# A change to a kernel

A Trainium2 kernel in raw Bass. Each change is traced through the code before it is run; then its result is given, and at the end why.

## The inputs

The reference program's inputs, by name, type and shape:

~~~text
x: float32 [4, 1024, 1024]
ctx_512: float32 [4, 1024, 256]
L0_xattn_W_k: float32 [256, 256]
L0_xattn_b_k: float32 [256]
L0_xattn_ln_gamma: float32 [1024]
L0_xattn_ln_beta: float32 [1024]
L0_ffn_gate_w: float32 [1024, 8]
L0_ffn_w1: float32 [8, 1024, 3584]
L0_ffn_w2: float32 [8, 3584, 1024]
L0_ffn_w3: float32 [8, 1024, 3584]
~~~

## The kernel

This version passes the check below. Parts that the changes do not touch are left out, as marked.

~~~python
import concourse.bass as bass
from concourse import mybir
from contextlib import ExitStack
F32 = mybir.dt.float32
F32R = mybir.dt.float32r
I32 = mybir.dt.int32
U32 = mybir.dt.uint32
ALU = mybir.AluOpType
ACT = mybir.ActivationFunctionType
AX = mybir.AxisListType
P = 128
BATCH, SEQ, D = 4, 1024, 1024
CD = 256
E, M = 8, 3584
T = BATCH * SEQ
KT = D // P
MT = M // P
BANK = 512
UNIT = 4
UNITS = SEQ // (UNIT * P)
BT = SEQ // P
LIST = T
NOROW = T
SB = 3
PADROW = E * LIST
TAB = PADROW + 2 * BT * P
SLOTS = (2 * T // P + E + 2 * E) // SB
META = 32
assert SLOTS < META
LN_EPS, SIM_EPS = 1e-5, 1e-6
SIM_SCALE = 1024 ** -0.5
class Chain:
    def __init__(self, eng, sem, base, per_pass):
        self.eng, self.sem, self.base, self.n, self.per_pass = eng, sem, base, 0, per_pass
    def __call__(self, ins):
        self.n += 1
        ins.then_inc(self.sem, 1)
        self.eng.wait_ge(self.sem, self.base + self.n)
    def close(self):
        assert self.n == self.per_pass, (self.n, self.per_pass)
def attend_and_route(nc, x, ctx_in, W_k, b_k, gamma, beta, gate_w, x1_out, x2_rows, table, meta):
    with ExitStack() as st:
        def sb(name, shape, dt=F32):
            return st.enter_context(nc.sbuf_tensor(name, shape, dt))
        def sem(name):
            return st.enter_context(nc.semaphore(name))
# ... lines 47 to 57 left out
        before = sb("before", [P, P])
# ... lines 59 to 102 left out
        ebase = sb("ebase", [P, E])
# ... lines 104 to 106 left out
        c8 = sb("c8", [P, 12, E])
        i8 = sb("i8", [P, 2, E], I32)
        sidx = sb("sidx", [1, META, E], I32)
        sl = sb("sl", [1, 8, META, E])
        metaf = sb("metaf", [1, 4, META])
        ring = st.enter_context(nc.psum_tensor("ring", [P, 2, BANK], F32))
        simp = st.enter_context(nc.psum_tensor("simp", [P, 2, D], F32))
        rout = st.enter_context(nc.psum_tensor("rout", [P, BANK], F32))
# ... lines 115 to 146 left out
        s_dv = sem("s_dv")
# ... lines 148 to 154 left out
        def _(sp):
            def load_x(tile, u):
                sp.dma_start(xin[:, u, :, :], xr[bass.ds(tile, UNIT)].rearrange("t p d -> p t d")
                             ).then_inc(s_xin[u], 16)
            def load_ctx(b):
                sp.dma_start(ctxt[:, :, :], ctxr[bass.ds(b, 1)].rearrange("b p t c -> p (b t) c")
                             ).then_inc(s_ctx, 16)
            sp.dma_start(wk_in[:, :, :], W_k.rearrange("(a p) c -> p a c", p=P)).then_inc(s_const, 16)
            load_ctx(0)
            load_x(0, 0)
            sp.dma_start(bk_row[:, :], b_k.rearrange("(a n) -> a n", a=1)).then_inc(s_const, 16)
            sp.dma_start(gam[:, :], gamma.partition_broadcast(P)).then_inc(s_const, 16)
            sp.dma_start(bet[:, :], beta.partition_broadcast(P)).then_inc(s_const, 16)
            sp.dma_start(gw[:, :, :], gate_w.rearrange("(k p) e -> p k e", p=P)).then_inc(s_const, 16)
            load_x(UNIT, 1)
            def body(b, last):
                if not last:
                    sp.wait_ge(s_ev, b * RING_B + RING_PRE)
                    load_ctx(b + 1)
                for what, t in BODY[last]:
                    if what == "x1":
                        sp.wait_ge(s_x1, b * BT + t + 1)
                        sp.dma_start(outr[bass.ds(b * BT + t, 1)].rearrange("t p d -> (t p) d"),
                                     x1[:, t % 2, :]).then_inc(s_st[t % 2], 16)
                        if t % UNIT == UNIT - 1 and not last:
                            load_x(b * BT + t - (UNIT - 1) + BT, t // UNIT)
                    elif what == "x2":
                        sp.wait_ge(s_x2, b * BT + t + 1)
                        sp.dma_start(x2r[bass.ds(b * BT + t, 1)].rearrange("t p d -> (t p) d"),
                                     x2[:, t % 2, :]).then_inc(s_st[t % 2], 16)
            with sp.Fori(0, BATCH - 1) as b:
                body(b, False)
            body(BATCH - 1, True)
            for i in range(2):
                sp.wait_ge(s_st[i], BATCH * BT // 2 * 32 + 32)
# ... lines 190 to 244 left out
            def body(b, last):
                step = Chain(pool, s_pq, b * POOL_STEPS + POOL_PRE, POOL_STEPS - (POOL_PRE if last else 0))
                sets = 0
                for what, t in BODY[last]:
                    rstd(step, b, what, t)
                    if what in ("x1", "x2") and sets < 2 * BT:
                        scatter(sets)
                        sets += 1
                assert sets == 2 * BT
                step.close()
                pool.wait_ge(s_rec, b + 1)
                nc.gpsimd.tensor_tensor(rowid[:, :], rowid[:, :], seqs[:, :], ALU.add).then_inc(s_row, 1)
# ... lines 257 to 269 left out
            def turn(n, g0, source):
                pe.wait_ge(s_ev, g0 + n - 1)
                for j, a in enumerate(source):
                    mm = pe.transpose(ring[:, n % 2, j * P:(j + 1) * P], a, ident[:, :])
                mm.then_inc(s_ring, 1)
# ... lines 275 to 340 left out
            def body(b, last):
                n = 0
                for what, t in BODY[last]:
                    n = stage(b, b * RING_B + RING_PRE, n, what, t, AFTER[last])
                pe.wait_ge(s_both, b + 1)
                pe.matmul(rkp[:, :, :], before[:, :], both[:, :, :], start=True, stop=False)
                for q in range(BT):
                    mm = pe.matmul(rkp[:, q + 1:BT + 1, :], onesm[:, :],
                                   both[:, q:q + 1, :].to_broadcast([P, BT - q, E]), start=False, stop=(q == BT - 1))
                mm.then_inc(s_rk, 1)
# ... lines 351 to 365 left out
            def put(g0, n, out, in_):
                act.wait_ge(s_ring, g0 + n + 1)
                nc.scalar.activation(out, in_, ACT.Copy).then_inc(s_ev, 1)
                return n + 1
# ... lines 370 to 398 left out
            def body(b, last):
                n = 0
                for what, t in BODY[last]:
                    n = stage(b, b * RING_B + RING_PRE, n, what, t)
                act.wait_ge(s_lgr, b + 1)
                nc.scalar.activation(pr[:, :, :], lg[:, :, :], ACT.Exp).then_inc(s_pe, 1)
# ... lines 405 to 414 left out
        def _(dve):
            V = nc.vector
# ... lines 417 to 476 left out
            def route(step, b):
                def wide(a):
                    return a.unsqueeze(2).to_broadcast([P, BT, E])
                def pref_b():
                    return preff[:, :].unsqueeze(1).to_broadcast([P, BT, E])
                dve.wait_ge(s_lg, b * BT + BT)
                step(V.tensor_reduce(m1[:, :], lgp, AX.X, ALU.max))
                V.tensor_tensor(lg[:, :, :], lgp, wide(m1[:, :]), ALU.subtract).then_inc(s_lgr, 1)
                dve.wait_ge(s_pe, b + 1)
                step(V.tensor_reduce(msum[:, :], pr[:, :, :], AX.X, ALU.add))
# ... lines 487 to 497 left out
                choose(m2[:, :], oh2[:, :, :])
                V.tensor_tensor(both[:, 0:BT, :], oh1[:, :, :], oh2[:, :, :], ALU.add).then_inc(s_both, 1)
                step(V.tensor_tensor(msum[:, :], m1[:, :], m2[:, :], ALU.add))
                step(V.reciprocal(mk[:, :], msum[:, :]))
# ... lines 502 to 513 left out
            for what, t in PROLOGUE:
                stage(None, 0, what, t, AFTER_PRE.get(("turn1", t - 2)))
            def body(b, last):
                step = Chain(dve, s_dv, b * DV_STEPS, DV_STEPS)
                for what, t in BODY[last]:
                    turned = AFTER[last].get(("turn1", t - 2), 0)
                    stage(step, b, what, t, b * RING_B + RING_PRE + turned)
                route(step, b)
                step.close()
            with dve.Fori(0, BATCH - 1) as b:
                body(b, False)
            body(BATCH - 1, True)
            step = Chain(dve, s_dv, BATCH * DV_STEPS, 38)
            cnt, has, blk, nsl, two, end, beg, th = (c8[:, i, :] for i in range(8))
            tmp, tm2 = c8[:, 8, :], c8[:, 9, :]
            step(V.tensor_tensor(cnt, lbase[:, :], ebase[:, :], ALU.subtract))
            step(V.tensor_scalar(has, cnt, 1.0, None, ALU.min))
# ... lines 531 to 536 left out
            step(V.tensor_scalar(i8[:, 1, :], i8[:, 0, :], 8, None, ALU.logical_shift_right))
            step(V.tensor_copy(nsl, i8[:, 1, :]))
            step(V.scalar_tensor_tensor(out=two, in0=nsl, scalar=3.0, in1=blk, op0=ALU.mult, op1=ALU.subtract))
            step(V.tensor_tensor(th, nsl, two, ALU.subtract))
            step(V.tensor_copy(tmp, nsl))
            step(V.tensor_copy(tm2[:, 0:1], tmp[:, 0:1]))
            step(V.tensor_tensor(tm2[:, 1:E], tmp[:, 1:E], tmp[:, 0:E - 1], ALU.add))
            step(V.tensor_copy(tmp[:, 0:2], tm2[:, 0:2]))
            step(V.tensor_tensor(tmp[:, 2:E], tm2[:, 2:E], tm2[:, 0:E - 2], ALU.add))
            step(V.tensor_copy(end[:, 0:4], tmp[:, 0:4]))
            step(V.tensor_tensor(end[:, 4:E], tmp[:, 4:E], tmp[:, 0:E - 4], ALU.add))
            step(V.tensor_tensor(beg, end, nsl, ALU.subtract))
            def by_slot(a):
                return a[0:1, :].unsqueeze(1).to_broadcast([1, META, E])
            s_i, mine, i_in, over, t_a, t_b = (sl[:, i, :, :] for i in range(6))
            step(V.tensor_copy(s_i, sidx[:, :, :]))
            step(V.tensor_tensor(t_a, s_i, by_slot(beg), ALU.is_ge))
            step(V.tensor_tensor(t_b, s_i, by_slot(end), ALU.is_lt))
            step(V.tensor_tensor(mine, t_a, t_b, ALU.mult))
            step(V.tensor_tensor(i_in, s_i, by_slot(beg), ALU.subtract))
            step(V.tensor_tensor(over, i_in, by_slot(th), ALU.subtract))
            step(V.tensor_scalar(t_a, over, 0.0, float(-P), ALU.max, ALU.mult))
            step(V.scalar_tensor_tensor(out=t_a, in0=i_in, scalar=float(SB * P), in1=t_a, op0=ALU.mult, op1=ALU.add))
            step(V.tensor_tensor(t_a, t_a, by_slot(ebase[:, :]), ALU.add))
            step(V.tensor_tensor(t_a, t_a, mine, ALU.mult))
            step(V.tensor_reduce(metaf[:, 1, :], t_a, AX.X, ALU.add))
            step(V.tensor_scalar(t_b, over, 0.0, None, ALU.is_ge))
            step(V.tensor_scalar(t_b, t_b, -1.0, float(SB), ALU.mult, ALU.add))
            step(V.tensor_tensor(t_b, t_b, mine, ALU.mult))
            step(V.tensor_reduce(metaf[:, 3, :], t_b, AX.X, ALU.add))
            step(V.tensor_tensor(t_a, mine, by_slot(eidf[:, :]), ALU.mult))
            step(V.tensor_reduce(metaf[:, 0, :], t_a, AX.X, ALU.add))
            is3, pl = sl[:, 6, :, 0], sl[:, 7, :, 0]
            V.tensor_scalar(is3, metaf[:, 3, :], float(SB), None, ALU.is_equal)
            step(V.tensor_scalar(pl, metaf[:, 1, :], float(2 * P - PADROW), None, ALU.add))
            V.tensor_tensor(pl, pl, is3, ALU.mult).then_inc(s_dv, 1)
            dve.wait_ge(s_dv, BATCH * DV_STEPS + 39)
            V.tensor_scalar(metaf[:, 2, :], pl, float(PADROW), None, ALU.add).then_inc(s_dv, 1)
            dve.wait_ge(s_dv, BATCH * DV_STEPS + 40)
            V.tensor_copy(meta[:, :, :], metaf[:, :, :]).then_inc(s_dv, 1)
            step.close()
UNIT_STEPS = [("scores", 0, 0), ("exp", 0, 0), ("sim", 0, 2), ("stats", 0, 2), ("x1", 0, 0), ("scores", 0, 1),
              ("exp", 0, 1), ("sim", 0, 3), ("xstats", 1, 0), ("x2", 0, 0), ("turn2", 0, 0), ("norm", 1, 0),
# ... lines 580 to 584 left out
              ("sim", 1, 1), ("stats", 1, 1), ("turn2", 0, 3), ("logits", 0, 3)]
def unit_order(u, last):
    next_batch = u == UNITS - 1
    return [(what, (u + later) * UNIT + r) for what, later, r in UNIT_STEPS
            if not (what in ("ctxT", "kvT", "kv") and not next_batch) and not (later and next_batch and last)]
def ring_after(steps):
    size = {"ctxT": 4, "kvT": 4, "kv": 4, "turn1": 2, "outA": 1, "outB": 1, "turn2": 2}
    n, after = 0, {}
    for step in steps:
        n += size.get(step[0], 0)
        after[step] = n
    return n, after
PROLOGUE = [("ctxT", 0), ("kvT", 0), ("xstats", 0), ("norm", 0), ("norm", 1),
            ("turn1", 0), ("turn1", 1), ("kv", 0), ("norm", 2), ("norm", 3), ("turn1", 2), ("turn1", 3), ("outA", 0), ("outB", 0), ("sim", 0), ("stats", 0), ("sim", 1), ("stats", 1)]
BODY = {last: [step for u in range(UNITS) for step in unit_order(u, last)] for last in (False, True)}
AFTER = {last: ring_after(BODY[last])[1] for last in (False, True)}
RING_PRE, AFTER_PRE = ring_after([("turn2", -1)] + PROLOGUE)
RING_B = ring_after(BODY[False])[0]
POOL_PRE = 3
POOL_STEPS = UNITS + 2 * BT
DV_STEPS = 2 * BT + 1 + 3 + 5 + 1 + 5 + 2 + 2 + 1 + 4 + 1
def experts(nc, w1, w3, w2, out, x2_rows, table, meta):
    STEP4 = MT // 4 - 1
    with ExitStack() as st:
        def sb(name, shape, dt=F32):
            return st.enter_context(nc.sbuf_tensor(name, shape, dt))
        def sem(name):
            return st.enter_context(nc.semaphore(name))
# ... lines 613 to 616 left out
        hi2 = [sb(f"hi2_{i}", [P, D], F32R) for i in range(2)]
        lo2 = [sb(f"lo2_{i}", [P, D], F32R) for i in range(2)]
# ... lines 619 to 623 left out
        hhi = [sb(f"hhi_{i}", [P, SB * P], F32R) for i in range(2)]
        hlo = [sb(f"hlo_{i}", [P, SB * P], F32R) for i in range(2)]
        y = sb("y", [P, SB, D])
        id_g = sb("id_g", [P, SB, 2], I32)
        id_s = sb("id_s", [P, SB, 2], I32)
        ident = sb("ident2", [P, P])
        ticks = sb("ticks", [P, 2])
        p1 = st.enter_context(nc.psum_tensor("p1", [P, BANK], F32))
        p3 = st.enter_context(nc.psum_tensor("p3", [P, BANK], F32))
        acc = st.enter_context(nc.psum_tensor("acc", [P, SB, D], F32))
        s_raw13 = [sem(f"s_raw13_{i}") for i in range(2)]
        s_raw2 = [sem(f"s_raw2_{i}") for i in range(2)]
        s_hi13 = sem("s_hi13")
        s_lo13 = sem("s_lo13")
        s_hi2 = sem("s_hi2")
        s_lo2 = sem("s_lo2")
        s_h1 = sem("s_h1")
        s_h3 = sem("s_h3")
        s_sil = sem("s_sil")
        s_hid = sem("s_hid")
        s_hhi = sem("s_hhi")
        s_hlo = sem("s_hlo")
# ... lines 646 to 649 left out
        s_ya = sem("s_ya")
        s_yd = sem("s_yd")
        s_idg = sem("s_idg")
        s_ids = sem("s_ids")
        s_xg = sem("s_xg")
        s_sc = sem("s_sc")
        s_id = sem("s_id")
        s_tick = sem("s_tick")
        out_rows = out.rearrange("b s d -> (b s) d")
        w1v = w1.rearrange("e (k p) m -> e p k m", p=P)
        w3v = w3.rearrange("e (k p) m -> e p k m", p=P)
        w2v = w2.rearrange("e (m p) d -> e p m d", p=P)
        block = st.enter_context(nc.Block())
        def slot_value(eng, row, s, most):
            return eng.value_load(meta[0:1, row, bass.ds(s, 1)], min_val=0, max_val=most)
        @block.sync
        def _(sp):
            def load(e, pair, parity, s):
                if not (isinstance(pair, int) and pair == 0 and isinstance(s, int)):
                    sp.wait_ge(s_lo13, s * MT + pair * 2 - 2)
                sp.dma_start(raw13[parity][:, 0], w1v[bass.ds(e, 1), :, :, bass.ds(pair * 2 * P, 2 * P)].rearrange(
                    "e p k m -> (e p) k m")).then_inc(s_raw13[parity], 16)
                sp.dma_start(raw13[parity][:, 1], w3v[bass.ds(e, 1), :, :, bass.ds(pair * 2 * P, 2 * P)].rearrange(
                    "e p k m -> (e p) k m")).then_inc(s_raw13[parity], 16)
                if not (isinstance(pair, int) and pair == 0 and isinstance(s, int)):
                    sp.wait_ge(s_lo2, s * MT + pair * 2 - 2)
                sp.dma_start(raw2[parity][:, :, :], w2v[bass.ds(e, 1), :, bass.ds(pair * 2, 2), :].rearrange(
                    "e p m d -> (e p) m d")).then_inc(s_raw2[parity], 16)
            e0 = slot_value(sp, 0, 0, E - 1)
            load(e0, 0, 0, 0)
            with sp.Fori(0, SLOTS) as s:
                nb = slot_value(sp, 3, s, SB)
                with sp.If(nb >= 2):
                    e = slot_value(sp, 0, s, E - 1)
                    with sp.Fori(0, MT // 4 - 1) as i:
                        load(e, i * 2 + 1, 1, s)
                        load(e, i * 2 + 2, 0, s)
                    load(e, MT // 2 - 1, 1, s)
                nxt = slot_value(sp, 3, s + 1, SB)
                with sp.If(nxt >= 2):
                    e = slot_value(sp, 0, s + 1, E - 1)
                    load(e, 0, 0, s + 1)
        @block.scalar
        def _(act):
            def split13(s, fills, par4):
                j, half = par4 // 2, par4 % 2
                act.wait_ge(s_raw13[j], (s * (MT // 4) + fills) * 32)
                nc.scalar.activation(hi13[par4 % 2][:, :, :, :].rearrange("p a k c -> p (a k) c"),
                                     raw13[j][:, :, :, half * P:(half + 1) * P].rearrange("p a k c -> p (a k) c"),
                                     ACT.Copy).then_inc(s_hi13, 1)
            def tile(s, base, q, quad, last):
                g = s * MT + base
                if not last:
                    act.wait_ge(s_h3, g + q)
                    split13(s, quad + (1 if q == 3 else 0), (q + 1) % 4)
                act.wait_ge(s_h1, g + q + 1)
                act.wait_ge(s_hid, g + q)
                nc.scalar.activation(sil[:, :], p1[:, 0:SB * P], ACT.Silu).then_inc(s_sil, 1)
                act.wait_ge(s_raw2[q // 2], (s * (MT // 4) + quad) * 16)
                nc.scalar.activation(hi2[q % 2][:, :], raw2[q // 2][:, q % 2, :], ACT.Copy).then_inc(s_hi2, 1)
                act.wait_ge(s_hid, g + q + 1)
                nc.scalar.activation(hhi[q % 2][:, :], hid[:, :], ACT.Copy).then_inc(s_hhi, 1)
            def rows_split(n):
                for q in range(2 * SB):
                    blk, k = q // 2, 4 * (q % 2)
                    act.wait_ge(s_t, n * (2 * SB) + q + 1)
                    nc.scalar.activation(xhi[:, k:k + 4, blk * P:(blk + 1) * P],
                                         (p1, p3)[q % 2][:, :].rearrange("p (k i) -> p k i", k=4),
                                         ACT.Copy).then_inc(s_thi, 1)
            rows_split(0)
            split13(0, 1, 0)
            with act.Fori(0, SLOTS) as s:
                nb = slot_value(act, 3, s, SB)
                nxt = slot_value(act, 3, s + 1, SB)
                with act.If(nb >= 2):
                    with act.Fori(0, STEP4) as i:
                        for q in range(4):
                            tile(s, i * 4, q, i + 1, False)
                    for q in range(4):
                        tile(s, STEP4 * 4, q, STEP4 + 1, q == 3)
                    rows_split(s + 1)
                with act.If(nxt >= 2):
                    split13(s + 1, 1, 0)
                with act.If(nb >= 2):
                    act.wait_ge(s_ids, s * 32 + 32)
                    act.wait_ge(s_out, s + 1)
                    act.wait_ge(s_sc, s * (SB * 16))
                    for j in range(SB):
                        last = nc.scalar.activation(y[:, j, 0:BANK], acc[:, j, 0:BANK], ACT.Copy,
                                                    scale=id_s[:, j, 1:2].bitcast(F32))
                    last.then_inc(s_ya, 1)
        @block.vector
        def _(dve):
            V = nc.vector
            def split13(s, m, par4):
                j, half = par4 // 2, par4 % 2
                g = s * MT + m
                dve.wait_ge(s_hi13, g + 1)
                V.tensor_tensor(lo13[par4 % 2][:, :, :, :].rearrange("p a k c -> p (a k) c"),
                                raw13[j][:, :, :, half * P:(half + 1) * P].rearrange("p a k c -> p (a k) c"),
                                hi13[par4 % 2][:, :, :, :].rearrange("p a k c -> p (a k) c").bitcast(F32),
                                ALU.subtract).then_inc(s_lo13, 1)
            def tile(s, base, q, last):
                g = s * MT + base
                if not last:
                    split13(s, base + (q + 1), (q + 1) % 4)
                dve.wait_ge(s_h3, g + q + 1)
                dve.wait_ge(s_sil, g + q + 1)
                dve.wait_ge(s_hlo, g + q)
                V.tensor_tensor(hid[:, :], sil[:, :], p3[:, 0:SB * P], ALU.mult).then_inc(s_hid, 1)
                dve.wait_ge(s_hi2, g + q + 1)
                V.tensor_tensor(lo2[q % 2][:, :], raw2[q // 2][:, q % 2, :], hi2[q % 2][:, :].bitcast(F32),
                                ALU.subtract).then_inc(s_lo2, 1)
                dve.wait_ge(s_hhi, g + q + 1)
                V.tensor_tensor(hlo[q % 2][:, :], hid[:, :], hhi[q % 2][:, :].bitcast(F32),
                                ALU.subtract).then_inc(s_hlo, 1)
            def rows_split(n):
                for q in range(2 * SB):
                    blk, k = q // 2, 4 * (q % 2)
                    dve.wait_ge(s_thi, n * (2 * SB) + q + 1)
                    V.tensor_tensor(xlo[:, k:k + 4, blk * P:(blk + 1) * P],
                                    (p1, p3)[q % 2][:, :].rearrange("p (k i) -> p k i", k=4),
                                    xhi[:, k:k + 4, blk * P:(blk + 1) * P].bitcast(F32),
                                    ALU.subtract).then_inc(s_tlo, 1)
            rows_split(0)
            split13(0, 0, 0)
            with dve.Fori(0, SLOTS) as s:
                nb = slot_value(dve, 3, s, SB)
                nxt = slot_value(dve, 3, s + 1, SB)
                with dve.If(nb >= 2):
                    with dve.Fori(0, STEP4) as i:
                        for q in range(4):
                            tile(s, i * 4, q, False)
                    for q in range(4):
                        tile(s, STEP4 * 4, q, q == 3)
                    rows_split(s + 1)
                with dve.If(nxt >= 2):
                    split13(s + 1, 0, 0)
                with dve.If(nb >= 2):
                    dve.wait_ge(s_ids, s * 32 + 32)
                    dve.wait_ge(s_out, s + 1)
                    dve.wait_ge(s_sc, s * (SB * 16))
                    for j in range(SB):
                        last = V.tensor_scalar(y[:, j, BANK:D], acc[:, j, BANK:D], id_s[:, j, 1:2].bitcast(F32), None,
                                               ALU.mult)
                    last.then_inc(s_yd, 1)
        @block.tensor
        def _(pe):
            def hidden(s, m, par, nb, after_rows):
                g = s * MT + m
                n = nb * P
                pe.wait_ge(s_lo13, g + 1)
                if after_rows:
                    pe.wait_ge(s_tlo, s * (2 * SB) + 2 * SB)
                else:
                    pe.wait_ge(s_sil, g)
                for a, (bank, done) in enumerate(((p1, s_h1), (p3, s_h3))):
                    if a == 1 and not after_rows:
                        pe.wait_ge(s_hid, g)
                    for k in range(KT):
                        pe.matmul(bank[:, 0:n], hi13[par][:, a, k, :], xhi[:, k, 0:n], start=(k == 0), stop=False)
                        pe.matmul(bank[:, 0:n], hi13[par][:, a, k, :], xlo[:, k, 0:n], start=False, stop=False)
                        mm = pe.matmul(bank[:, 0:n], lo13[par][:, a, k, :], xhi[:, k, 0:n], start=False,
                                       stop=(k == KT - 1))
                    mm.then_inc(done, 1)
            def down(s, m, par, nb, first, last, blocks=None):
                g = s * MT + m
                pe.wait_ge(s_hlo, g + 1)
                pe.wait_ge(s_lo2, g + 1)
                for j in blocks if blocks is not None else range(nb):
                    for h in range(2):
                        o = acc[:, j, h * BANK:(h + 1) * BANK]
                        rows, cols = slice(j * P, (j + 1) * P), slice(h * BANK, (h + 1) * BANK)
                        pe.matmul(o, hhi[par][:, rows], hi2[par][:, cols], start=first, stop=False)
                        pe.matmul(o, hhi[par][:, rows], lo2[par][:, cols], start=False, stop=False)
                        mm = pe.matmul(o, hlo[par][:, rows], hi2[par][:, cols], start=False, stop=last)
                return mm
            def turn(n, q, first=False):
                blk, k = q // 2, 4 * (q % 2)
                if q == 0:
                    pe.wait_ge(s_xg, n * (SB * 16) + SB * 16)
                if q >= 2:
                    pe.wait_ge(s_tlo, n * (2 * SB) + q - 1)
                elif not first:
                    pe.wait_ge((s_sil, s_hid)[q], n * MT)
                for j in range(4):
                    mm = pe.transpose((p1, p3)[q % 2][:, j * P:(j + 1) * P], xg[:, blk, (k + j) * P:(k + j + 1) * P],
                                      ident[:, :])
                mm.then_inc(s_t, 1)
            def slot(s, nb):
                hidden(s, 0, 0, nb, True)
                hidden(s, 1, 1, nb, False)
                pe.wait_ge(s_ya, s)
                pe.wait_ge(s_yd, s)
                down(s, 0, 0, nb, True, False)
                with pe.Fori(0, MT // 2 - 1) as i:
                    for j in range(2):
                        hidden(s, i * 2 + (2 + j), j, nb, False)
                        down(s, i * 2 + (1 + j), 1 - j, nb, False, False)
                turn(s + 1, 0)
                turn(s + 1, 1)
                down(s, MT - 1, 1, nb, False, True, [0])
                turn(s + 1, 2)
                turn(s + 1, 3)
                mm = down(s, MT - 1, 1, nb, False, True, range(1, nb))
                mm.then_inc(s_out, 1)
                turn(s + 1, 4)
                turn(s + 1, 5)
            pe.wait_ge(s_id, 2)
            for h in range(2):
                for c in range(4):
                    pe.transpose(acc[:, SB - 1, h * BANK + c * P:h * BANK + (c + 1) * P], ident[:, :], ident[:, :])
            for q in range(2 * SB):
                turn(0, q, first=True)
            with pe.Fori(0, SLOTS) as s:
                nb = slot_value(pe, 3, s, SB)
                with pe.If(nb == 3):
                    slot(s, 3)
                with pe.If(nb == 2):
                    slot(s, 2)
        @block.gpsimd
        def _(pool):
            pool.memset(ident[:, :], 1.0).then_inc(s_id, 1)
            pool.wait_ge(s_id, 1)
            nc.gpsimd.affine_select(out=ident[:, :], in_=ident[:, :], compare_op=ALU.is_equal, fill=0.0,
                                    base=0, pattern=[[1, P]], channel_multiplier=-1).then_inc(s_id, 1)
            def records(s, to, done):
                place = slot_value(pool, 1, s, E * LIST)
                third = slot_value(pool, 2, s, E * LIST)
                pool.dma_start(to[:, 0:2, :], table[bass.ds(place, 2 * P), :].rearrange("(j p) c -> p j c", p=P)
                               ).then_inc(done, 16)
                pool.dma_start(to[:, 2, :], table[bass.ds(third, P), :]).then_inc(done, 16)
            def tick(n):
                pool.wait_ge(s_tick, n + 1)
                nc.gpsimd.tensor_tensor(ticks[:, 0:1], ticks[:, 0:1], ticks[:, 1:2], ALU.add).then_inc(s_tick, 1)
            def gather(n, ticked):
                records(n, id_g, s_idg)
                pool.wait_ge(s_idg, n * 32 + 32)
                tick(ticked)
                for j in range(SB):
                    pool.indirect_dma_start(out=xg[:, j, :], out_offset=None, in_=x2_rows,
                                            in_offset=bass.IndirectOffsetOnAxis(ap=id_g[:, j, 0:1], axis=0)
                                            ).then_inc(s_xg, 16)
            nc.gpsimd.memset(ticks[:, :], 0.0).then_inc(s_tick, 1)
            gather(0, 0)
            with pool.Fori(0, SLOTS) as s:
                nb = slot_value(pool, 3, s, SB)
                with pool.If(nb >= 2):
                    pool.wait_ge(s_t, s * (2 * SB) + 2 * SB)
                    pool.wait_ge(s_xg, s * (SB * 16) + SB * 16)
                    gather(s + 1, s * 2 + 1)
                    records(s, id_s, s_ids)
                    pool.wait_ge(s_ids, s * 32 + 32)
                    pool.wait_ge(s_ya, s + 1)
                    pool.wait_ge(s_yd, s + 1)
                    tick(s * 2 + 2)
                    for j in range(SB):
                        pool.indirect_dma_start(
                            out=out_rows, out_offset=bass.IndirectOffsetOnAxis(ap=id_s[:, j, 0:1], axis=0),
                            in_=y[:, j, :], in_offset=None, compute_op=ALU.add, bounds_check=T - 1,
                            oob_is_err=False).then_inc(s_sc, 16)
                    pool.wait_ge(s_sc, s * (SB * 16) + SB * 16)
def moe_kernel(nc, x, ctx_in, W_k, b_k, gamma, beta, gate_w, w1, w2, w3, out):
    x2_rows = nc.dram_tensor("x2_rows", [T + 1, D], F32, kind="Internal").ap()
    table = nc.dram_tensor("table", [TAB, 2], I32, kind="Internal").ap()
    with nc.sbuf_tensor("meta", [1, 4, META], I32) as meta:
        attend_and_route(nc, x, ctx_in, W_k, b_k, gamma, beta, gate_w, out, x2_rows, table, meta)
        experts(nc, w1, w3, w2, out, x2_rows, table, meta)
_INS = ['x', 'ctx_512', 'L0_xattn_W_k', 'L0_xattn_b_k', 'L0_xattn_ln_gamma', 'L0_xattn_ln_beta', 'L0_ffn_gate_w',
        'L0_ffn_w1', 'L0_ffn_w2', 'L0_ffn_w3']
def kernel(**inputs):
# ... lines 921 to 925 left out
    for name in _INS:
        a = _np.ascontiguousarray(inputs[name])
        arrays[f"in_{name}"] = a
        args.append(nc.dram_tensor(f"in_{name}", a.shape, mybir.dt.from_np(a.dtype), kind="ExternalInput").ap())
    args.append(nc.dram_tensor("out_x", (BATCH, SEQ, D), F32, kind="ExternalOutput").ap())
# ... lines 931 to 934 left out
~~~

## The check

Each version is built for the chip and then run in the instruction-level simulator with its race detector on. The run must end, and the outputs must be finite and agree with the reference within bounds. A version can fail by a data race, a semaphore race, a deadlock, NaN or inf, wrong values, a read of memory that it has not written, or a refusal by the build. The simulator fills memory that was never written with NaN and refuses most reads of bytes that still belong to an earlier tile. The race detector takes semaphore waits and drains, with what follows from them, as order. Queue order serves between TensorE's matmuls and transposes, except in the row-tile case below; on another engine it does not order a compute instruction's write after an earlier compute instruction's read, whatever the distance. It also counts as data races, when nothing orders them, two engines on one PSUM bank and 32-partition quadrant, reads included; two matmuls from different row tiles of one tiling mode into one bank and quadrant; and two Pool instructions in which different Q7 cores both read or both write the same 16 partitions, the cores being counted from each operand's start partition. A wait on an engine's compute instruction covers its earlier compute instructions. Most reads of SBUF or PSUM bytes last written under another tensor's name are refused, padding included.

## Change 1, to the kernel above

~~~diff
--- before.py
+++ after.py
@@ -26,6 +26,9 @@
 TAB = PADROW + 2 * BT * P
 SLOTS = (2 * T // P + E + 2 * E) // SB
 META = 32
+META_STEPS = 45
+GROUP = 32
+WIDTHS = range(2 * P // GROUP, SB * P // GROUP + 1)
 assert SLOTS < META
 LN_EPS, SIM_EPS = 1e-5, 1e-6
 SIM_SCALE = 1024 ** -0.5
@@ -108,6 +111,7 @@
         i8 = sb("i8", [P, 2, E], I32)
         sidx = sb("sidx", [1, META, E], I32)
         sl = sb("sl", [1, 8, META, E])
+        im = sb("im", [1, 2, META], I32)
         metaf = sb("metaf", [1, 4, META])
         ring = st.enter_context(nc.psum_tensor("ring", [P, 2, BANK], F32))
         simp = st.enter_context(nc.psum_tensor("simp", [P, 2, D], F32))
@@ -523,8 +527,8 @@
             with dve.Fori(0, BATCH - 1) as b:
                 body(b, False)
             body(BATCH - 1, True)
-            step = Chain(dve, s_dv, BATCH * DV_STEPS, 38)
-            cnt, has, blk, nsl, two, end, beg, th = (c8[:, i, :] for i in range(8))
+            step = Chain(dve, s_dv, BATCH * DV_STEPS, META_STEPS)
+            cnt, has, blk, nsl, two, end, beg = (c8[:, i, :] for i in range(7))
             tmp, tm2 = c8[:, 8, :], c8[:, 9, :]
             step(V.tensor_tensor(cnt, lbase[:, :], ebase[:, :], ALU.subtract))
             step(V.tensor_scalar(has, cnt, 1.0, None, ALU.min))
@@ -537,10 +541,8 @@
             step(V.tensor_scalar(i8[:, 1, :], i8[:, 0, :], 8, None, ALU.logical_shift_right))
             step(V.tensor_copy(nsl, i8[:, 1, :]))
             step(V.scalar_tensor_tensor(out=two, in0=nsl, scalar=3.0, in1=blk, op0=ALU.mult, op1=ALU.subtract))
-            step(V.tensor_tensor(th, nsl, two, ALU.subtract))
-            step(V.tensor_copy(tmp, nsl))
-            step(V.tensor_copy(tm2[:, 0:1], tmp[:, 0:1]))
-            step(V.tensor_tensor(tm2[:, 1:E], tmp[:, 1:E], tmp[:, 0:E - 1], ALU.add))
+            step(V.tensor_copy(tm2[:, 0:1], nsl[:, 0:1]))
+            step(V.tensor_tensor(tm2[:, 1:E], nsl[:, 1:E], nsl[:, 0:E - 1], ALU.add))
             step(V.tensor_copy(tmp[:, 0:2], tm2[:, 0:2]))
             step(V.tensor_tensor(tmp[:, 2:E], tm2[:, 2:E], tm2[:, 0:E - 2], ALU.add))
             step(V.tensor_copy(end[:, 0:4], tmp[:, 0:4]))
@@ -548,32 +550,38 @@
             step(V.tensor_tensor(beg, end, nsl, ALU.subtract))
             def by_slot(a):
                 return a[0:1, :].unsqueeze(1).to_broadcast([1, META, E])
-            s_i, mine, i_in, over, t_a, t_b = (sl[:, i, :, :] for i in range(6))
+            s_i, mine, i_in, start, t_a, t_b = (sl[:, i, :, :] for i in range(6))
             step(V.tensor_copy(s_i, sidx[:, :, :]))
             step(V.tensor_tensor(t_a, s_i, by_slot(beg), ALU.is_ge))
             step(V.tensor_tensor(t_b, s_i, by_slot(end), ALU.is_lt))
             step(V.tensor_tensor(mine, t_a, t_b, ALU.mult))
             step(V.tensor_tensor(i_in, s_i, by_slot(beg), ALU.subtract))
-            step(V.tensor_tensor(over, i_in, by_slot(th), ALU.subtract))
-            step(V.tensor_scalar(t_a, over, 0.0, float(-P), ALU.max, ALU.mult))
-            step(V.scalar_tensor_tensor(out=t_a, in0=i_in, scalar=float(SB * P), in1=t_a, op0=ALU.mult, op1=ALU.add))
-            step(V.tensor_tensor(t_a, t_a, by_slot(ebase[:, :]), ALU.add))
+            step(V.tensor_tensor(t_a, i_in, by_slot(two), ALU.min))
+            step(V.scalar_tensor_tensor(out=start, in0=i_in, scalar=float(SB), in1=t_a, op0=ALU.mult,
+                                        op1=ALU.subtract))
+            step(V.scalar_tensor_tensor(out=t_a, in0=start, scalar=float(P), in1=by_slot(ebase[:, :]), op0=ALU.mult,
+                                        op1=ALU.add))
             step(V.tensor_tensor(t_a, t_a, mine, ALU.mult))
             step(V.tensor_reduce(metaf[:, 1, :], t_a, AX.X, ALU.add))
-            step(V.tensor_scalar(t_b, over, 0.0, None, ALU.is_ge))
-            step(V.tensor_scalar(t_b, t_b, -1.0, float(SB), ALU.mult, ALU.add))
-            step(V.tensor_tensor(t_b, t_b, mine, ALU.mult))
-            step(V.tensor_reduce(metaf[:, 3, :], t_b, AX.X, ALU.add))
+            step(V.scalar_tensor_tensor(out=t_a, in0=start, scalar=float(-P), in1=by_slot(cnt), op0=ALU.mult,
+                                        op1=ALU.add))
+            step(V.tensor_scalar(t_a, t_a, float(2 * P), None, ALU.max))
+            step(V.tensor_tensor(t_b, i_in, by_slot(two), ALU.is_lt))
+            step(V.tensor_scalar(t_b, t_b, float(-P), float(SB * P), ALU.mult, ALU.add))
+            step(V.tensor_tensor(t_a, t_a, t_b, ALU.min))
+            step(V.tensor_tensor(t_a, t_a, mine, ALU.mult))
+            step(V.tensor_reduce(metaf[:, 0, :], t_a, AX.X, ALU.add))
+            step(V.tensor_scalar(im[:, 0, :], metaf[:, 0, :], float(GROUP - 1), None, ALU.add))
+            step(V.tensor_scalar(im[:, 1, :], im[:, 0, :], 5, None, ALU.logical_shift_right))
+            step(V.tensor_copy(metaf[:, 3, :], im[:, 1, :]))
             step(V.tensor_tensor(t_a, mine, by_slot(eidf[:, :]), ALU.mult))
             step(V.tensor_reduce(metaf[:, 0, :], t_a, AX.X, ALU.add))
             is3, pl = sl[:, 6, :, 0], sl[:, 7, :, 0]
-            V.tensor_scalar(is3, metaf[:, 3, :], float(SB), None, ALU.is_equal)
+            step(V.tensor_scalar(is3, metaf[:, 3, :], float(2 * P // GROUP), None, ALU.is_gt))
             step(V.tensor_scalar(pl, metaf[:, 1, :], float(2 * P - PADROW), None, ALU.add))
-            V.tensor_tensor(pl, pl, is3, ALU.mult).then_inc(s_dv, 1)
-            dve.wait_ge(s_dv, BATCH * DV_STEPS + 39)
-            V.tensor_scalar(metaf[:, 2, :], pl, float(PADROW), None, ALU.add).then_inc(s_dv, 1)
-            dve.wait_ge(s_dv, BATCH * DV_STEPS + 40)
-            V.tensor_copy(meta[:, :, :], metaf[:, :, :]).then_inc(s_dv, 1)
+            step(V.tensor_tensor(pl, pl, is3, ALU.mult))
+            step(V.tensor_scalar(metaf[:, 2, :], pl, float(PADROW), None, ALU.add))
+            step(V.tensor_copy(meta[:, :, :], metaf[:, :, :]))
             step.close()
 UNIT_STEPS = [("scores", 0, 0), ("exp", 0, 0), ("sim", 0, 2), ("stats", 0, 2), ("x1", 0, 0), ("scores", 0, 1),
               ("exp", 0, 1), ("sim", 0, 3), ("xstats", 1, 0), ("x2", 0, 0), ("turn2", 0, 0), ("norm", 1, 0),
@@ -604,7 +612,6 @@
 POOL_STEPS = UNITS + 2 * BT
 DV_STEPS = 2 * BT + 1 + 3 + 5 + 1 + 5 + 2 + 2 + 1 + 4 + 1
 def experts(nc, w1, w3, w2, out, x2_rows, table, meta):
-    STEP4 = MT // 4 - 1
     with ExitStack() as st:
         def sb(name, shape, dt=F32):
             return st.enter_context(nc.sbuf_tensor(name, shape, dt))
@@ -627,7 +634,8 @@
         id_g = sb("id_g", [P, SB, 2], I32)
         id_s = sb("id_s", [P, SB, 2], I32)
         ident = sb("ident2", [P, P])
-        ticks = sb("ticks", [P, 2])
+        ticks = sb("ticks", [P, 3])
+        free_at_start = sb("free_at_start", [P, 8])
         p1 = st.enter_context(nc.psum_tensor("p1", [P, BANK], F32))
         p3 = st.enter_context(nc.psum_tensor("p3", [P, BANK], F32))
         acc = st.enter_context(nc.psum_tensor("acc", [P, SB, D], F32))
@@ -653,6 +661,7 @@
         s_ids = sem("s_ids")
         s_xg = sem("s_xg")
         s_sc = sem("s_sc")
+        s_added = sem("s_added")
         s_id = sem("s_id")
         s_tick = sem("s_tick")
         out_rows = out.rearrange("b s d -> (b s) d")
@@ -666,27 +675,24 @@
         def _(sp):
             def load(e, pair, parity, s):
                 if not (isinstance(pair, int) and pair == 0 and isinstance(s, int)):
-                    sp.wait_ge(s_lo13, s * MT + pair * 2 - 2)
+                    sp.wait_ge(s_lo13, s * MT + pair * 2 - 1)
                 sp.dma_start(raw13[parity][:, 0], w1v[bass.ds(e, 1), :, :, bass.ds(pair * 2 * P, 2 * P)].rearrange(
                     "e p k m -> (e p) k m")).then_inc(s_raw13[parity], 16)
                 sp.dma_start(raw13[parity][:, 1], w3v[bass.ds(e, 1), :, :, bass.ds(pair * 2 * P, 2 * P)].rearrange(
                     "e p k m -> (e p) k m")).then_inc(s_raw13[parity], 16)
                 if not (isinstance(pair, int) and pair == 0 and isinstance(s, int)):
-                    sp.wait_ge(s_lo2, s * MT + pair * 2 - 2)
+                    sp.wait_ge(s_lo2, s * MT + pair * 2 - 1)
                 sp.dma_start(raw2[parity][:, :, :], w2v[bass.ds(e, 1), :, bass.ds(pair * 2, 2), :].rearrange(
                     "e p m d -> (e p) m d")).then_inc(s_raw2[parity], 16)
             e0 = slot_value(sp, 0, 0, E - 1)
             load(e0, 0, 0, 0)
             with sp.Fori(0, SLOTS) as s:
-                nb = slot_value(sp, 3, s, SB)
-                with sp.If(nb >= 2):
+                with sp.If(slot_value(sp, 3, s, WIDTHS[-1]) > 0):
                     e = slot_value(sp, 0, s, E - 1)
                     with sp.Fori(0, MT // 4 - 1) as i:
                         load(e, i * 2 + 1, 1, s)
                         load(e, i * 2 + 2, 0, s)
                     load(e, MT // 2 - 1, 1, s)
-                nxt = slot_value(sp, 3, s + 1, SB)
-                with sp.If(nxt >= 2):
                     e = slot_value(sp, 0, s + 1, E - 1)
                     load(e, 0, 0, s + 1)
         @block.scalar
@@ -697,17 +703,16 @@
                 nc.scalar.activation(hi13[par4 % 2][:, :, :, :].rearrange("p a k c -> p (a k) c"),
                                      raw13[j][:, :, :, half * P:(half + 1) * P].rearrange("p a k c -> p (a k) c"),
                                      ACT.Copy).then_inc(s_hi13, 1)
-            def tile(s, base, q, quad, last):
+            def tile(s, base, q, quad):
                 g = s * MT + base
-                if not last:
-                    act.wait_ge(s_h3, g + q)
-                    split13(s, quad + (1 if q == 3 else 0), (q + 1) % 4)
+                act.wait_ge(s_h3, g + q + 1)
+                split13(s, quad + (1 if q == 3 else 0), (q + 1) % 4)
                 act.wait_ge(s_h1, g + q + 1)
-                act.wait_ge(s_hid, g + q)
+                act.wait_ge(s_hid, g + q + 1)
                 nc.scalar.activation(sil[:, :], p1[:, 0:SB * P], ACT.Silu).then_inc(s_sil, 1)
                 act.wait_ge(s_raw2[q // 2], (s * (MT // 4) + quad) * 16)
                 nc.scalar.activation(hi2[q % 2][:, :], raw2[q // 2][:, q % 2, :], ACT.Copy).then_inc(s_hi2, 1)
-                act.wait_ge(s_hid, g + q + 1)
+                act.wait_ge(s_hid, g + q + 2)
                 nc.scalar.activation(hhi[q % 2][:, :], hid[:, :], ACT.Copy).then_inc(s_hhi, 1)
             def rows_split(n):
                 for q in range(2 * SB):
@@ -719,21 +724,14 @@
             rows_split(0)
             split13(0, 1, 0)
             with act.Fori(0, SLOTS) as s:
-                nb = slot_value(act, 3, s, SB)
-                nxt = slot_value(act, 3, s + 1, SB)
-                with act.If(nb >= 2):
-                    with act.Fori(0, STEP4) as i:
+                with act.If(slot_value(act, 3, s, WIDTHS[-1]) > 0):
+                    with act.Fori(0, MT // 4) as i:
                         for q in range(4):
-                            tile(s, i * 4, q, i + 1, False)
-                    for q in range(4):
-                        tile(s, STEP4 * 4, q, STEP4 + 1, q == 3)
+                            tile(s, i * 4, q, i + 1)
                     rows_split(s + 1)
-                with act.If(nxt >= 2):
-                    split13(s + 1, 1, 0)
-                with act.If(nb >= 2):
                     act.wait_ge(s_ids, s * 32 + 32)
                     act.wait_ge(s_out, s + 1)
-                    act.wait_ge(s_sc, s * (SB * 16))
+                    act.wait_ge(s_added, s + 1)
                     for j in range(SB):
                         last = nc.scalar.activation(y[:, j, 0:BANK], acc[:, j, 0:BANK], ACT.Copy,
                                                     scale=id_s[:, j, 1:2].bitcast(F32))
@@ -749,13 +747,12 @@
                                 raw13[j][:, :, :, half * P:(half + 1) * P].rearrange("p a k c -> p (a k) c"),
                                 hi13[par4 % 2][:, :, :, :].rearrange("p a k c -> p (a k) c").bitcast(F32),
                                 ALU.subtract).then_inc(s_lo13, 1)
-            def tile(s, base, q, last):
+            def tile(s, base, q):
                 g = s * MT + base
-                if not last:
-                    split13(s, base + (q + 1), (q + 1) % 4)
-                dve.wait_ge(s_h3, g + q + 1)
+                split13(s, base + (q + 1), (q + 1) % 4)
+                dve.wait_ge(s_h3, g + q + 2)
                 dve.wait_ge(s_sil, g + q + 1)
-                dve.wait_ge(s_hlo, g + q)
+                dve.wait_ge(s_hlo, g + q + 1)
                 V.tensor_tensor(hid[:, :], sil[:, :], p3[:, 0:SB * P], ALU.mult).then_inc(s_hid, 1)
                 dve.wait_ge(s_hi2, g + q + 1)
                 V.tensor_tensor(lo2[q % 2][:, :], raw2[q // 2][:, q % 2, :], hi2[q % 2][:, :].bitcast(F32),
@@ -771,59 +768,55 @@
                                     (p1, p3)[q % 2][:, :].rearrange("p (k i) -> p k i", k=4),
                                     xhi[:, k:k + 4, blk * P:(blk + 1) * P].bitcast(F32),
                                     ALU.subtract).then_inc(s_tlo, 1)
+            for i, free in enumerate((s_lo13, s_lo2, s_hid, s_hlo, s_yd, s_ya, s_h3)):
+                V.memset(free_at_start[:, i:i + 1], 0.0).then_inc(free, 1)
             rows_split(0)
             split13(0, 0, 0)
             with dve.Fori(0, SLOTS) as s:
-                nb = slot_value(dve, 3, s, SB)
-                nxt = slot_value(dve, 3, s + 1, SB)
-                with dve.If(nb >= 2):
-                    with dve.Fori(0, STEP4) as i:
+                with dve.If(slot_value(dve, 3, s, WIDTHS[-1]) > 0):
+                    with dve.Fori(0, MT // 4) as i:
                         for q in range(4):
-                            tile(s, i * 4, q, False)
-                    for q in range(4):
-                        tile(s, STEP4 * 4, q, q == 3)
+                            tile(s, i * 4, q)
                     rows_split(s + 1)
-                with dve.If(nxt >= 2):
-                    split13(s + 1, 0, 0)
-                with dve.If(nb >= 2):
                     dve.wait_ge(s_ids, s * 32 + 32)
                     dve.wait_ge(s_out, s + 1)
-                    dve.wait_ge(s_sc, s * (SB * 16))
+                    dve.wait_ge(s_added, s + 1)
                     for j in range(SB):
                         last = V.tensor_scalar(y[:, j, BANK:D], acc[:, j, BANK:D], id_s[:, j, 1:2].bitcast(F32), None,
                                                ALU.mult)
                     last.then_inc(s_yd, 1)
         @block.tensor
         def _(pe):
-            def hidden(s, m, par, nb, after_rows):
+            def hidden(s, m, par, n, after_rows):
                 g = s * MT + m
-                n = nb * P
-                pe.wait_ge(s_lo13, g + 1)
+                pe.wait_ge(s_lo13, g + 2)
                 if after_rows:
                     pe.wait_ge(s_tlo, s * (2 * SB) + 2 * SB)
                 else:
                     pe.wait_ge(s_sil, g)
                 for a, (bank, done) in enumerate(((p1, s_h1), (p3, s_h3))):
                     if a == 1 and not after_rows:
-                        pe.wait_ge(s_hid, g)
+                        pe.wait_ge(s_hid, g + 1)
                     for k in range(KT):
                         pe.matmul(bank[:, 0:n], hi13[par][:, a, k, :], xhi[:, k, 0:n], start=(k == 0), stop=False)
                         pe.matmul(bank[:, 0:n], hi13[par][:, a, k, :], xlo[:, k, 0:n], start=False, stop=False)
                         mm = pe.matmul(bank[:, 0:n], lo13[par][:, a, k, :], xhi[:, k, 0:n], start=False,
                                        stop=(k == KT - 1))
                     mm.then_inc(done, 1)
-            def down(s, m, par, nb, first, last, blocks=None):
-                g = s * MT + m
-                pe.wait_ge(s_hlo, g + 1)
-                pe.wait_ge(s_lo2, g + 1)
-                for j in blocks if blocks is not None else range(nb):
+            def down_part(par, j, h, first, last):
+                o = acc[:, j, h * BANK:(h + 1) * BANK]
+                rows, cols = slice(j * P, (j + 1) * P), slice(h * BANK, (h + 1) * BANK)
+                pe.matmul(o, hhi[par][:, rows], hi2[par][:, cols], start=first, stop=False)
+                pe.matmul(o, hhi[par][:, rows], lo2[par][:, cols], start=False, stop=False)
+                return pe.matmul(o, hlo[par][:, rows], hi2[par][:, cols], start=False, stop=last)
+            def down_ready(s, m):
+                pe.wait_ge(s_hlo, s * MT + m + 2)
+                pe.wait_ge(s_lo2, s * MT + m + 2)
+            def down(s, m, par, nb, first):
+                down_ready(s, m)
+                for j in range(nb):
                     for h in range(2):
-                        o = acc[:, j, h * BANK:(h + 1) * BANK]
-                        rows, cols = slice(j * P, (j + 1) * P), slice(h * BANK, (h + 1) * BANK)
-                        pe.matmul(o, hhi[par][:, rows], hi2[par][:, cols], start=first, stop=False)
-                        pe.matmul(o, hhi[par][:, rows], lo2[par][:, cols], start=False, stop=False)
-                        mm = pe.matmul(o, hlo[par][:, rows], hi2[par][:, cols], start=False, stop=last)
-                return mm
+                        down_part(par, j, h, first, False)
             def turn(n, q, first=False):
                 blk, k = q // 2, 4 * (q % 2)
                 if q == 0:
@@ -831,30 +824,35 @@
                 if q >= 2:
                     pe.wait_ge(s_tlo, n * (2 * SB) + q - 1)
                 elif not first:
-                    pe.wait_ge((s_sil, s_hid)[q], n * MT)
+                    pe.wait_ge((s_sil, s_hid)[q], n * MT + q)
                 for j in range(4):
                     mm = pe.transpose((p1, p3)[q % 2][:, j * P:(j + 1) * P], xg[:, blk, (k + j) * P:(k + j + 1) * P],
                                       ident[:, :])
                 mm.then_inc(s_t, 1)
-            def slot(s, nb):
-                hidden(s, 0, 0, nb, True)
-                hidden(s, 1, 1, nb, False)
-                pe.wait_ge(s_ya, s)
-                pe.wait_ge(s_yd, s)
-                down(s, 0, 0, nb, True, False)
-                with pe.Fori(0, MT // 2 - 1) as i:
+            def slot(s, n):
+                nb = -(-n // P)
+                hidden(s, 0, 0, n, True)
+                hidden(s, 1, 1, n, False)
+                pe.wait_ge(s_ya, s + 1)
+                pe.wait_ge(s_yd, s + 1)
+                down(s, 0, 0, nb, True)
+                with pe.Fori(0, MT // 2 - 2) as i:
                     for j in range(2):
-                        hidden(s, i * 2 + (2 + j), j, nb, False)
-                        down(s, i * 2 + (1 + j), 1 - j, nb, False, False)
-                turn(s + 1, 0)
-                turn(s + 1, 1)
-                down(s, MT - 1, 1, nb, False, True, [0])
-                turn(s + 1, 2)
-                turn(s + 1, 3)
-                mm = down(s, MT - 1, 1, nb, False, True, range(1, nb))
+                        hidden(s, i * 2 + (2 + j), j, n, False)
+                        down(s, i * 2 + (1 + j), 1 - j, nb, False)
+                hidden(s, MT - 2, 0, n, False)
+                down(s, MT - 3, 1, nb, False)
+                hidden(s, MT - 1, 1, n, False)
+                parts = [(par, j, h) for par in range(2) for j in range(nb) for h in range(2)]
+                turns = {SB: (2, 3, 5, 6, 8, 9), 2: (2, 3, 4, 5, 6, 7)}[nb]
+                for at, (par, j, h) in enumerate(parts):
+                    for q in range(2 * SB):
+                        if turns[q] == at:
+                            turn(s + 1, q)
+                    if j == 0 and h == 0:
+                        down_ready(s, MT - 2 + par)
+                    mm = down_part(par, j, h, False, par == 1)
                 mm.then_inc(s_out, 1)
-                turn(s + 1, 4)
-                turn(s + 1, 5)
             pe.wait_ge(s_id, 2)
             for h in range(2):
                 for c in range(4):
@@ -862,11 +860,10 @@
             for q in range(2 * SB):
                 turn(0, q, first=True)
             with pe.Fori(0, SLOTS) as s:
-                nb = slot_value(pe, 3, s, SB)
-                with pe.If(nb == 3):
-                    slot(s, 3)
-                with pe.If(nb == 2):
-                    slot(s, 2)
+                width = slot_value(pe, 3, s, WIDTHS[-1])
+                for w in WIDTHS[::-1]:
+                    with pe.If(width == w):
+                        slot(s, w * GROUP)
         @block.gpsimd
         def _(pool):
             pool.memset(ident[:, :], 1.0).then_inc(s_id, 1)
@@ -890,18 +887,18 @@
                     pool.indirect_dma_start(out=xg[:, j, :], out_offset=None, in_=x2_rows,
                                             in_offset=bass.IndirectOffsetOnAxis(ap=id_g[:, j, 0:1], axis=0)
                                             ).then_inc(s_xg, 16)
+            nc.gpsimd.memset(free_at_start[:, 7:8], 0.0).then_inc(s_added, 1)
             nc.gpsimd.memset(ticks[:, :], 0.0).then_inc(s_tick, 1)
             gather(0, 0)
             with pool.Fori(0, SLOTS) as s:
-                nb = slot_value(pool, 3, s, SB)
-                with pool.If(nb >= 2):
+                with pool.If(slot_value(pool, 3, s, WIDTHS[-1]) > 0):
                     pool.wait_ge(s_t, s * (2 * SB) + 2 * SB)
                     pool.wait_ge(s_xg, s * (SB * 16) + SB * 16)
                     gather(s + 1, s * 2 + 1)
                     records(s, id_s, s_ids)
                     pool.wait_ge(s_ids, s * 32 + 32)
-                    pool.wait_ge(s_ya, s + 1)
-                    pool.wait_ge(s_yd, s + 1)
+                    pool.wait_ge(s_ya, s + 2)
+                    pool.wait_ge(s_yd, s + 2)
                     tick(s * 2 + 2)
                     for j in range(SB):
                         pool.indirect_dma_start(
@@ -909,6 +906,10 @@
                             in_=y[:, j, :], in_offset=None, compute_op=ALU.add, bounds_check=T - 1,
                             oob_is_err=False).then_inc(s_sc, 16)
                     pool.wait_ge(s_sc, s * (SB * 16) + SB * 16)
+                    pool.wait_ge(s_added, s + 1)
+                    pool.wait_ge(s_raw2[0], s * (MT // 4 * 16) + (MT // 4 * 16 + 16))
+                    nc.gpsimd.tensor_tensor(ticks[:, 2:3], ticks[:, 2:3], ticks[:, 1:2], ALU.add
+                                            ).then_inc(s_added, 1)
 def moe_kernel(nc, x, ctx_in, W_k, b_k, gamma, beta, gate_w, w1, w2, w3, out):
     x2_rows = nc.dram_tensor("x2_rows", [T + 1, D], F32, kind="Internal").ap()
     table = nc.dram_tensor("table", [TAB, 2], I32, kind="Internal").ap()
~~~

### Trace

1. Hunks in order.
   - Constants META_STEPS=45, GROUP=32, WIDTHS=8..12.
   - New SBUF `im`.
   - Meta arithmetic: `th` and `over` gone, two-block slots first, `metaf` row 3 now a width in groups of 32, every operation chained.
   - experts: `ticks` gains a column, `free_at_start` and `s_added` appear.
   - SP waits on `s_lo13`/`s_lo2` rise by 1, and the next slot's load is unconditional in an active slot.
   - ACT and DVE: `tile` always splits ahead, waits rise by 1, the `s_sc` wait becomes `s_added`; DVE adds seven memsets with increments.
   - PE: `hidden` takes n columns, `down_part`/`down_ready` appear, the slot tail is interleaved, five width branches replace two.
   - Pool: memset on `s_added`, `s_ya`/`s_yd` waits +1, a closing tick after `s_raw2[0]`.

2. Does the chain close at 45? The old code has 32 printed `step` calls before its wait for 39, so the six omitted lines hold 6 of the 38. New: 2+6, then 10 from `i8[:, 1, :]` to `beg` (18), 5 to `i_in` (23), 5 to the row 1 reduce (28), 7 to the row 0 reduce (35), 3 for `im` and row 3 (38), 2 for the expert id (40), 5 to `meta` (45). It matches `META_STEPS`, and each operation waits on the previous one, the two uses of `metaf[:, 0, :]` included. How the omitted lines compute `blk` is not visible.

3. Are the slot numbers right? `two` = 3*nsl-blk. Take blk=7, cnt=800: nsl=3, two=2. Starts 3i-min(i,2) are 0, 2, 4. Rows: i=0 max(800,256) min 256 = 256; i=1 256; i=2 800-512=288, min 384 = 288. Widths (rows+31)>>5: 8, 8, 9. The blocks cover 0..6. For blk=2, cnt=90: two=1, start 0, remainder 90 raised to 256, width 8. A full last slot gives 415>>5=12. An unused slot gives 31>>5=0, and `> 0` skips it. `is3` is width > 8, so `third` is place+256, otherwise PADROW. All values are integers far below 2^24, exact in the fp32 ALU. The shift works on int32 `im`, written one step earlier under its own name. Operands start at partition 0 in SBUF. `value_load` bounds of 12 hold, and s+1 reaches 29 < 32.

4. What sits in columns n..383 when n=288? `hidden` writes `p1[:, 0:n]`, while `Silu` reads `p1[:, 0:SB * P]` and `hid` reads p3 likewise. All six turns precede each slot, and turns 4 and 5 fill all 512 columns of p1 and p3 with transposed rows. The stale columns are written and finite. They feed only rows at or beyond the list's count, since n is at least the remaining rows; those are the same padding rows whose ids the old slots already scattered with `bounds_check=T - 1`. Column i of xhi affects only output row i, so real rows are untouched.

5. Are the shifted semaphores consistent? The memsets raise `s_lo13, s_lo2, s_hid, s_hlo, s_yd, s_ya, s_h3` by 1. PE hidden for tile 0 waits lo13>=2: memset plus first split. Tile 1 waits sil>=1 and hid>=2. DVE tile 0 waits h3>=2, sil>=1, hlo>=1. ACT tile 0 waits h3>=1, hid>=1, then hid>=2 before `hhi`. `down_ready` for tile 0 asks hlo>=2, lo2>=2. SP pair 1 asks lo13>=1; pair 2 asks 3, meaning tiles 0 and 1 are split. Each equals the old condition plus the seed. `turn` q=1 asks n*28+1 on hid, q=0 asks n*28 on unseeded sil.

6. Can two producers satisfy one wait on `s_h3` or `s_ya`? ACT's h3>=1 could be met by DVE's memset or PE's first hidden. PE reaches that hidden only after lo13>=2, whose split follows all seven memsets on DVE, and a wait covers earlier instructions. So the seed always lands first. ACT's first real `s_ya` increment follows `s_out`>=1, which follows PE's ya>=1. Both are ordered. The memsets write separate columns, column 7 being Pool's.

7. Does the extra split at tile 27 break a buffer? ACT waits h3>=28s+28: tile 26 has finished with `hi13[0]`. It waits raw13[0] at (7s+8)*32, the fill from `load(e, 0, 0, s + 1)`. That load waits lo13>=28(s+1)-1, i.e. tile 25 split, so raw13[0] is free, and likewise lo2. DVE's split waits hi13>=28s+29, matching one initial split plus 28 per slot. PE's next hidden waits 28(s+1)+2, exactly this split. In the final active slot the load still happens and its expert id is 0, in range.

8. Could the new tail deadlock? The loop runs i=0..11: hidden 2..25, down 1..24. Then hidden 26, down 25, hidden 27, and the parts of down 26 and 27. Before part 2, turn 0 waits sil of tile 27, which needs hidden 27, hid 26 and the spare load; none needs later PE work. Turn 1 waits hid 27. Turn 2 waits tlo 1, from row copies that need turn 0 and ACT/DVE's tile 27, both available. For nb=3 `down_ready(27)` comes at part 6 after turn 3; hlo 27 precedes the row splits on DVE. For nb=2 it comes at part 4, and turns end at 7 < 8. All six turns issue.

9. Do those turns race? xhi is rewritten after `s_t` of a turn that follows hidden 27 on PE; the Trainium skill's TensorE page states that matmuls complete in program order. A p1 turn waits tlo two earlier, after both ACT and DVE read that bank; p3 likewise. hi2/hhi reuse at tile 27 waits h1 of hidden 27, which follows down 25. `s_out` is still on the last acc write; ACT and DVE read different acc halves, hence different banks.

10. Was the removed `s_sc` wait replaced? Seed 1; after slot s Pool waits sc>=48(s+1), then increments `s_added` to s+2. Evacuation of slot s waits s+1, thus scatter s-1 completed and y is free. `ticks[:, 2:3]` is written by the memset, waited through `s_tick`, and later by its own waited predecessor. Each Q7 core keeps its own partitions.

11. Does the raw2 wait hang? 112s+128 is fill 7s+8 of raw2[0], the spare load, gated only on lo2 of tile 25. The next raw2[0] fill needs split work that itself waits for that value, so no in-flight mixture meets it. It also covers the last unused weight load; ACT's split covers raw13.

12. Legality: no matmul output exceeds 384 columns in `hidden` or 512 in acc, within one bank. Growth is a few hundred bytes per partition.

13. No fault stands. The riskiest new access is the split of slot s+1's tile 0 inside tile 27; `act.wait_ge(s_h3, g + q + 1)` with the matching raw13 fill closes it. What remains is the omitted block arithmetic, should it rely on the old slot order. The forecast is a pass.

Verdict before the run: it passes the check (chance of passing: 88 in 100).

### Result

The version passed the check.

## Why change 1 passed

A near version failed with a semaphore race:

~~~text
SemaphoreRace: The program ends on core 0 but no engine of the core is ordered after these semaphore increments. Wait for each on core 0 before the program ends (a plain Pool drain also waits for Pool's own DMAs):
  semaphore $136 s_raw2_0: SP (I-2966) (incremented it to 2704)
~~~

From that version to this one:

~~~diff
--- before.py
+++ after.py
@@ -635,5 +635,5 @@
         id_s = sb("id_s", [P, SB, 2], I32)
         ident = sb("ident2", [P, P])
-        ticks = sb("ticks", [P, 2])
+        ticks = sb("ticks", [P, 3])
         free_at_start = sb("free_at_start", [P, 8])
         p1 = st.enter_context(nc.psum_tensor("p1", [P, BANK], F32))
@@ -908,5 +908,7 @@
                     pool.wait_ge(s_sc, s * (SB * 16) + SB * 16)
                     pool.wait_ge(s_added, s + 1)
-                    nc.gpsimd.memset(free_at_start[:, 7:8], 0.0).then_inc(s_added, 1)
+                    pool.wait_ge(s_raw2[0], s * (MT // 4 * 16) + (MT // 4 * 16 + 16))
+                    nc.gpsimd.tensor_tensor(ticks[:, 2:3], ticks[:, 2:3], ticks[:, 1:2], ALU.add
+                                            ).then_inc(s_added, 1)
 def moe_kernel(nc, x, ctx_in, W_k, b_k, gamma, beta, gate_w, w1, w2, w3, out):
     x2_rows = nc.dram_tensor("x2_rows", [T + 1, D], F32, kind="Internal").ap()
~~~

The easiest place to break is the spare load. In every active slot SP now issues `load(e, 0, 0, s + 1)`, even when slot s+1 is unused. In the last active slot that load still has increments to be waited for. ACT's `split13` inside tile 27 waits for `raw13[0]`, but its `s_raw2[0]` wait for the new fill would come only in the next slot's tile 0, which is never run.

The line that closes it is `pool.wait_ge(s_raw2[0], s * (MT // 4 * 16) + (MT // 4 * 16 + 16))`. Seven fills of 16 per slot plus the first give 112s + 128. At s = 23 this is 2576 + 128 = 2704, the value in the near version's message, so that run had 24 active slots. The near version lacked this wait, and the checker reported SP's increment to 2704 as one that no engine is ordered after.

The rule comes from the message: some engine must be ordered after such increments before the program ends. The wait cannot hang, since its fill needs `s_lo13` and `s_lo2` only up to tile 25. It is also unambiguous: the next `raw2[0]` fill needs splits that wait for this same value. The swap of the memset for a `tensor_tensor` on `ticks[:, 2:3]` was not run separately; the message does not ask for it.

On a chip. No chip run of this version is shown, and a pass in the simulator leaves that open.

The trace in hindsight. Step 11 decided it: it computed 112s + 128 as fill 7s + 8 and said the wait "also covers the last unused weight load", while ACT's split covers `raw13`. One phrase there is false: "gated only on lo2 of tile 25". In `load`, SP also passes `sp.wait_ge(s_lo13, s * MT + pair * 2 - 1)` first, which for pair 0 of slot s+1 is 28(s+1) - 1. This does not alter the conclusion, because DVE's split of tile 25 precedes that tile's `lo2` write. The recount of 45 chained steps and the tail positions of the turns hold. Step 13 ranked the tile 27 split as the riskiest access; the near run points to the `s_raw2[0]` wait instead. The doubt about the left-out block arithmetic is settled for the checked input only.

To carry over. When a prefetch loses its "next slot is used" condition, follow each of its DMA semaphores through the last active slot and find an engine that waits for its final value before the program ends.
